# Feed-forward row vectors (biases and layer-norm gains and shifts) moved to a layer-level buffer and loaded during attention

A Trainium2 kernel in raw Bass, reviewed for correctness before it was run.

## The reference

~~~python
import numpy as np
import jax
import jax.numpy as jnp
def _softmax(x, axis=-1):
    return jax.nn.softmax(x, axis=axis)
def _gelu(x):
    return jax.nn.gelu(x, approximate=True)
def _silu(x):
    return jax.nn.silu(x)
def _sigmoid(x):
    return jax.nn.sigmoid(x)
def _layernorm(x, axis=-1, eps=1e-5):
    m = jnp.mean(x, axis=axis, keepdims=True)
    v = jnp.var(x, axis=axis, keepdims=True)
    return (x - m) / jnp.sqrt(v + eps)
def _scatter_add(tgt, idx, src, axis=0):
    return tgt.at[idx].add(src)
def _segment_sum(src, seg, n):
    return jax.ops.segment_sum(src, seg, n)
kernel_name = 'mk_adj_seq_d1_adj_512_49997e'
def setup_inputs(seed: int = 0):
    np.random.seed(seed)
    _w = jnp.asarray
    def _rec_inputs():
        import jax
        import jax.numpy as jnp
        _gk = jax.random.key(seed)
        x = -0.0005207 + 1.001 * jax.random.normal(jax.random.fold_in(_gk, 1), (4096, 512), jnp.float32)
        _w = (1.0 + jnp.arange(4096, dtype=jnp.float32)) ** -0.5
        _w = _w / _w.mean()
        _pij = jnp.clip(0.00195312 * _w[:, None] * _w[None, :], 0.0, 1.0)
        _a = jax.random.uniform(jax.random.fold_in(_gk, 2), (4096, 4096)) < _pij
        adj = _a.astype(jnp.int32)
        return x, adj
    x, adj = _rec_inputs()
    def _L0_gnn_setup():
        import jax, jax.numpy as jnp
        import numpy as np
        D_MODEL = 512
        N_HEADS = 8
        D_K = D_MODEL // N_HEADS
        D_FF = 2048
        N = 4096
        EPS = 1e-05
        def _layer_norm(x, g, b):
            mu = jnp.mean(x, axis=-1, keepdims=True)
            var = jnp.mean(jnp.square(x - mu), axis=-1, keepdims=True)
            return (x - mu) * jax.lax.rsqrt(var + EPS) * g + b
        key = jax.random.key(seed)
        ks = jax.random.split(key, 16)
        s = 1.0 / np.sqrt(D_MODEL)
        sf = 1.0 / np.sqrt(D_FF)
        inp = {'h': jax.random.normal(ks[0], (N, D_MODEL), dtype=jnp.float32), 'adj': jax.random.randint(ks[1], (N, N), 0, 2, dtype=jnp.int32), 'Wq': jax.random.uniform(ks[2], (D_MODEL, D_MODEL), jnp.float32, -s, s), 'bq': jnp.zeros((D_MODEL,), jnp.float32), 'Wk': jax.random.uniform(ks[3], (D_MODEL, D_MODEL), jnp.float32, -s, s), 'bk': jnp.zeros((D_MODEL,), jnp.float32), 'Wv': jax.random.uniform(ks[4], (D_MODEL, D_MODEL), jnp.float32, -s, s), 'bv': jnp.zeros((D_MODEL,), jnp.float32), 'Wo': jax.random.uniform(ks[5], (D_MODEL, D_MODEL), jnp.float32, -s, s), 'bo': jnp.zeros((D_MODEL,), jnp.float32), 'W1': jax.random.uniform(ks[6], (D_FF, D_MODEL), jnp.float32, -s, s), 'b1': jnp.zeros((D_FF,), jnp.float32), 'W2': jax.random.uniform(ks[7], (D_MODEL, D_FF), jnp.float32, -sf, sf), 'b2': jnp.zeros((D_MODEL,), jnp.float32), 'ln1_g': jnp.ones((D_MODEL,), jnp.float32), 'ln1_b': jnp.zeros((D_MODEL,), jnp.float32), 'ln2_g': jnp.ones((D_MODEL,), jnp.float32), 'ln2_b': jnp.zeros((D_MODEL,), jnp.float32)}
        return inp
    _L0_gnn_all = _L0_gnn_setup()
    _L0_gnn_in = {k: v for k, v in _L0_gnn_all.items() if k in ('Wq', 'bq', 'Wk', 'bk', 'Wv', 'bv', 'Wo', 'bo', 'W1', 'b1', 'W2', 'b2', 'ln1_g', 'ln1_b', 'ln2_g', 'ln2_b', )}
    del _L0_gnn_all
    return {
        "x": x,
        "adj": adj,
        "L0_gnn_Wq": _L0_gnn_in["Wq"],
        "L0_gnn_bq": _L0_gnn_in["bq"],
        "L0_gnn_Wk": _L0_gnn_in["Wk"],
        "L0_gnn_bk": _L0_gnn_in["bk"],
        "L0_gnn_Wv": _L0_gnn_in["Wv"],
        "L0_gnn_bv": _L0_gnn_in["bv"],
        "L0_gnn_Wo": _L0_gnn_in["Wo"],
        "L0_gnn_bo": _L0_gnn_in["bo"],
        "L0_gnn_W1": _L0_gnn_in["W1"],
        "L0_gnn_b1": _L0_gnn_in["b1"],
        "L0_gnn_W2": _L0_gnn_in["W2"],
        "L0_gnn_b2": _L0_gnn_in["b2"],
        "L0_gnn_ln1_g": _L0_gnn_in["ln1_g"],
        "L0_gnn_ln1_b": _L0_gnn_in["ln1_b"],
        "L0_gnn_ln2_g": _L0_gnn_in["ln2_g"],
        "L0_gnn_ln2_b": _L0_gnn_in["ln2_b"],
    }
def reference(x, adj, L0_gnn_Wq, L0_gnn_bq, L0_gnn_Wk, L0_gnn_bk, L0_gnn_Wv, L0_gnn_bv, L0_gnn_Wo, L0_gnn_bo, L0_gnn_W1, L0_gnn_b1, L0_gnn_W2, L0_gnn_b2, L0_gnn_ln1_g, L0_gnn_ln1_b, L0_gnn_ln2_g, L0_gnn_ln2_b):
    import jax
    import jax.numpy as jnp
    def _L0_gnn_ref(h, adj, Wq, bq, Wk, bk, Wv, bv, Wo, bo, W1, b1, W2, b2, ln1_g, ln1_b, ln2_g, ln2_b):
        import jax, jax.numpy as jnp
        import numpy as np
        D_MODEL = 512
        N_HEADS = 8
        D_K = D_MODEL // N_HEADS
        D_FF = 2048
        N = 4096
        EPS = 1e-05
        def _layer_norm(x, g, b):
            mu = jnp.mean(x, axis=-1, keepdims=True)
            var = jnp.mean(jnp.square(x - mu), axis=-1, keepdims=True)
            return (x - mu) * jax.lax.rsqrt(var + EPS) * g + b
        n = h.shape[0]
        mask = adj.astype(jnp.float32) + jnp.eye(n, dtype=jnp.float32)
        q = (h @ Wq.T + bq).reshape(n, N_HEADS, D_K)
        k = (h @ Wk.T + bk).reshape(n, N_HEADS, D_K)
        v = (h @ Wv.T + bv).reshape(n, N_HEADS, D_K)
        scores = jnp.einsum('nhd,mhd->hnm', q, k) / jnp.sqrt(jnp.float32(D_K))
        scores = jnp.where(mask[None, :, :] == 0, jnp.float32(-1000000000.0), scores)
        attn = jax.nn.softmax(scores, axis=-1)
        ctx = jnp.einsum('hnm,mhd->nhd', attn, v).reshape(n, D_MODEL)
        attn_out = ctx @ Wo.T + bo
        h1 = _layer_norm(h + attn_out, ln1_g, ln1_b)
        ff = jax.nn.relu(h1 @ W1.T + b1) @ W2.T + b2
        h2 = _layer_norm(h1 + ff, ln2_g, ln2_b)
        return h2
    x = _L0_gnn_ref(x, adj, L0_gnn_Wq, L0_gnn_bq, L0_gnn_Wk, L0_gnn_bk, L0_gnn_Wv, L0_gnn_bv, L0_gnn_Wo, L0_gnn_bo, L0_gnn_W1, L0_gnn_b1, L0_gnn_W2, L0_gnn_b2, L0_gnn_ln1_g, L0_gnn_ln1_b, L0_gnn_ln2_g, L0_gnn_ln2_b)
    return x
_drawn_inputs = setup_inputs
def setup_inputs(seed=0):
    import zlib
    import numpy as np
    out = dict(_drawn_inputs(seed))
    spreads = {'L0_gnn_bq': (0.0, 0.8),
     'L0_gnn_bk': (0.0, 0.8),
     'L0_gnn_bv': (0.0, 0.1),
     'L0_gnn_bo': (0.0, 0.1),
     'L0_gnn_b1': (0.0, 0.1),
     'L0_gnn_b2': (0.0, 0.1),
     'L0_gnn_ln1_g': (1.0, 0.2),
     'L0_gnn_ln1_b': (0.0, 0.1),
     'L0_gnn_ln2_g': (1.0, 0.2),
     'L0_gnn_ln2_b': (0.0, 0.1)}
    factors = {}
    for name, (base, spread) in spreads.items():
        noise = np.random.default_rng([zlib.crc32(name.encode()), seed]).standard_normal(out[name].shape)
        drawn = base * np.exp(spread * noise) if base else spread * noise
        out[name] = jnp.asarray(drawn.astype(out[name].dtype))
    for name, factor in factors.items():
        out[name] = (out[name] * factor).astype(out[name].dtype)
    return out
~~~

## The kernel before

This version passed the check below.

Parts that the change does not touch are left out, as marked.

~~~python
import numpy as np
import concourse.bass as bass
from concourse import mybir
from contextlib import ExitStack
F32 = mybir.dt.float32
F32R = mybir.dt.float32r
BF16 = mybir.dt.bfloat16
F16 = mybir.dt.float16
I32 = mybir.dt.int32
U32 = mybir.dt.uint32
ALU = mybir.AluOpType
ACT = mybir.ActivationFunctionType
AX = mybir.AxisListType
P = 128
N = 4096
D = 512
H = 8
DK = D // H
F = 2048
EPS = 1e-5
SCALE = DK ** -0.5
CD = D // P
CF = F // P
T = N // P
G = 512
NG = N // G
TG = G // P
RF = 256
NF = N // RF
TF = RF // P
CK = 2
KEYS = CK * P
MASKED = -8e9
RESET = 1e30
BANK = 512
HB = BANK // KEYS
U = H // HB
NB = 4
ROUNDS = (T * (N // KEYS) + NB - 1) // NB
IMAX = (ROUNDS + 2) * NB
B = N // P
LO = 64
HI = N // LO
REC_K, REC_ADJ, REC_REL, REC = 0, CK, 2 * CK, 3 * CK
REC_TILE = N // CK
# ... lines 46 to 49 left out
def project_and_list(nc, a, q_tab, kv_tab, rec_tab, it_index, it_reset, rounds):
    with ExitStack() as ctx:
        sb = lambda name, shape, dt=F32: ctx.enter_context(nc.sbuf_tensor(f"qkv_{name}", shape, dt))
        sem = lambda name: ctx.enter_context(nc.semaphore(f"qkv_{name}"))
        ps = lambda name, shape: ctx.enter_context(nc.psum_tensor(f"qkv_{name}", shape, F32))
# ... lines 55 to 59 left out
        HALF = B // 2
# ... lines 61 to 101 left out
        BASE = 256
        w_in, c_in = sem("w_in"), sem("c_in")
        x_in = [sem(f"x_in_{b}") for b in range(2)]
        q_out = [sem(f"q_out_{b}") for b in range(2)]
# ... lines 106 to 123 left out
        def _(sp):
            def load(t, half, n):
                src = a["adj_tab"][bass.ds(t * N, N), :].rearrange("(p b) q -> p b q", b=B)
                sp.dma_start(adj[:, n, :, :], src[:, half * HALF:(half + 1) * HALF, :]).then_inc(adj_in[n], 16)
            for n, name in enumerate(("wqT", "wkT", "wvT")):
                sp.dma_start(w[n][:, :, :], a[name].rearrange("(c p) o -> p c o", p=P)).then_inc(w_in, 16)
            sp.dma_start(bq[:, :], a["bq"]).then_inc(w_in, 16)
# ... lines 131 to 142 left out
            LATE = 4
# ... lines 144 to 158 left out
        def _(pool):
# ... lines 160 to 169 left out
            def numbers(batch):
                for i in range(TG):
                    wait_alone(pool, passed, (lo_done, batch * TG + i + 1))
                    pool.tensor_tensor(oh_n[i % 2][:, :, :], oh_lo[i % 2][:, :, :],
                                       number[:, :].unsqueeze(2).broadcast_to([P, B, LO]), ALU.mult).then_inc(number_done, 1)
            load(0, 0)
            load(1, 1)
            for dst, name in ((own, "own"), (below, "below"), (iota, "iota"), (column, "column"),
                              (iota_item, "iota_item"), (slot, "slot"), (number, "number")):
                pool.dma_start(dst[:, :], a[name]).then_inc(c_in, 16)
            pool.dma_start(tile_c[:, :, :], a["tile_c"]).then_inc(c_in, 16)
            store(0, 0)
            load(2, 0)
# ... lines 183 to 244 left out
        def _(act):
# ... lines 246 to 251 left out
            def group(g, b):
                early = isinstance(g, int) and g < 2
                if not early:
                    act.wait_ge(q_out[b], g * 8 - 8 * b)
                for c in range(CD):
                    act.wait_ge(q_sum, g * CD + c + 1)
                    act.activation(q[b][:, :, c, :], q_ps[:, c % 2, :].rearrange("p (t q) -> p t q", q=P),
                                   ACT.Identity, bias=bq[:, c:c + 1]).then_inc(q_done, 1)
                if not early:
                    act.wait_ge(kv_out[b], g * 8 - 8 * b)
                for t in range(TG):
# ... lines 263 to 276 left out
        def _(dve):
            at = 0
            def link(ins):
# ... lines 280 to 282 left out
                dve.wait_ge(chain, at)
            dve.wait_ge(c_in, 16 * 8)
            link(dve.memset(ones[:, :], 1.0))
            link(dve.memset(inside[:, :, :], 1.0))
            link(dve.memset(inside[:, :, 0:1], 0.0))
            batch_from = at
            LINKS, ROW_LINKS = 9, 8
# ... lines 290 to 297 left out
            def one_hot(batch, i):
                t, b = batch * TG + i, i % 2
                if not (isinstance(t, int) and t < 2):
                    dve.wait_ge(list_sum, t - 1)
                wide = lambda ap: ap[:, bass.ds(t * B, B)].unsqueeze(2).broadcast_to([P, B, LO])
                counted = iota[:, 0:LO].unsqueeze(1).broadcast_to([P, B, LO])
                dve.tensor_tensor(oh_lo[b][:, :, :], wide(lo), counted, ALU.is_equal).then_inc(lo_done, 1)
                dve.tensor_tensor(oh_hi[b][:, :, :], wide(hi), counted, ALU.is_equal).then_inc(hi_done, 1)
            def places(n):
# ... lines 307 to 316 left out
                link(dve.tensor_copy(total[:, bass.ds(n * TG, TG)], l_ps[:, 0, BASE + TG:BASE + 2 * TG]))
                link(dve.tensor_tensor(place[:, :, :], place[:, :, :], before[:, :].unsqueeze(2).broadcast_to([P, TG, B]), ALU.add))
                link(dve.tensor_tensor(place[:, :, :], place[:, :, :], marks, ALU.mult))
                link(dve.tensor_scalar(place_i[:, :, :], place[:, :, :], -1.0, None, op0=ALU.add))
# ... lines 321 to 327 left out
            def rows(n):
# ... lines 329 to 332 left out
                nd = node[:, tiles, :]
                col = lambda ap: ap.unsqueeze(2).broadcast_to([HI, TG, LO])
                part = lambda c: rec[:, :, :, c:c + CK]
                r4 = lambda ap: ap.rearrange("h t (r c) -> h t r c", c=CK)
                z0, z1 = r0[:, :, :], r1[:, :, :]
                link(dve.tensor_tensor(z0, slot[:, :].unsqueeze(1).broadcast_to([HI, TG, LO]), col(total[0:HI, tiles]), ALU.is_lt))
                link(dve.scalar_tensor_tensor(nd, nd, float(N // 2 + 1), z0, op0=ALU.add, op1=ALU.mult))
                link(dve.tensor_scalar(part(REC_K), r4(nd), -1.0, 0.0, op0=ALU.add, op1=ALU.max))
# ... lines 341 to 398 left out
def attend(nc, early, adj_tab, q_tab, kv_tab, rec_tab, it_index, it_reset, rounds, b_k, ctx_out, ident_in, iota_in):
    with ExitStack() as ctx:
        sb = lambda name, shape, dt=F32: ctx.enter_context(nc.sbuf_tensor(f"att_{name}", shape, dt))
        ring = lambda name, shape, dt=F32: [sb(f"{name}_{b}", shape, dt) for b in range(NB)]
        ps = lambda name, shape: ctx.enter_context(nc.psum_tensor(f"att_{name}", shape, F32))
        sem = lambda name: ctx.enter_context(nc.semaphore(f"att_{name}"))
        sems = lambda name: [sem(f"{name}_{b}") for b in range(NB)]
        ident = sb("ident", [P, P])
        iota = sb("iota", [P, P])
        bk = sb("bk", [P, CD])
# ... lines 409 to 451 left out
        HH, UH = H // 2, U // 2
        TR = 1 + CD // HB
# ... lines 454 to 470 left out
        def _(sp):
            sp.dma_start(ident[:, :], ident_in).then_inc(const_in, 16)
            sp.dma_start(iota[:, :], iota_in).then_inc(const_in, 16)
            sp.dma_start(bk[:, :], b_k).then_inc(const_in, 16)
            sp.wait_ge(s_done, 1)
            for dst, src in early:
                sp.dma_start(dst, src).then_inc(early_in, 16)
            sp.wait_ge(early_in, 16 * len(early))
        @block.gpsimd
        def _(pool):
# ... lines 481 to 535 left out
        def _(pe):
# ... lines 537 to 541 left out
            def tr(it, n):
# ... lines 543 to 550 left out
                for j in range(1 if n == 0 else HB):
                    at = ((n - 1) * HB + j) * P
                    for c in range(CK):
                        src = maskT[it.b][:, c, :] if n == 0 else kv[it.b][:, c, at:at + P]
                        mm = pe.transpose(tr_ps[:, n % 2, (j * CK + c) * P:(j * CK + c + 1) * P], src, ident[:, :])
                mm.then_inc(tr_done, 1)
            def scores(it, u):
# ... lines 558 to 560 left out
                unless_first(it, u, it.i * U + u - 1, s_read)
                for j, h in enumerate(heads(u)):
                    rows = slice(h % 2 * DK, h % 2 * DK + DK)
                    mm = pe.matmul(s_ps[:, u % 2, j * KEYS:(j + 1) * KEYS], qT[it.b][rows, h // 2, :],
                                   kT[it.b][rows, h // 2, :], start=True, stop=True)
                mm.then_inc(s_done, 1)
            def probT(it, u):
                pe.wait_ge(p_done, it.i * U + u + 1)
                unless_first(it, u, it.i * U + u - 1, pT_read)
                for n in range(HB * CK):
                    h, c = heads(u)[n // CK], n % CK
                    mm = pe.transpose(pT_ps[:, u % 2, n * P:(n + 1) * P], s[it.b][:, h, c * P:(c + 1) * P], ident[:, :])
                mm.then_inc(pT_done, 1)
            def values(it, u):
# ... lines 575 to 652 left out
        def _(dve):
# ... lines 654 to 658 left out
            STAT, MASK, MERGE = 3, CK, 1
            PER = 2 * STAT + MASK + MERGE
            AHEAD = 2 * MASK + 2 * STAT
# ... lines 662 to 675 left out
            def scores(it, u):
# ... lines 677 to 680 left out
                wait_alone(dve, passed, (s_done, it.i * U + u + 1))
                for j, h in enumerate(heads(u)):
                    ins = dve.tensor_tensor_reduce(out=s[it.b][:, h, :], in0=s_ps[:, u % 2, j * KEYS:(j + 1) * KEYS], in1=mask[it.b][:, :],
                                                   scale=1.0, scalar=-3e38, op0=ALU.add, op1=ALU.max,
                                                   accum_out=gmax[it.b][:, h:h + 1])
                ins.then_inc(s_read, 1)
            def stats(it, half, at):
                hs = slice(HH * half, HH * half + HH)
                old, new = mrun[(it.b - 1) % NB][:, hs], mrun[it.b][:, hs]
                reset = it_reset[:, bass.ds(it.i, 1)]
                dve.wait_ge(s_read, it.i * U + UH * half + UH)
                if half == 0 and not it.first:
                    dve.wait_ge(p_done, (it.i - NB + 1) * U)
                link(dve.scalar_tensor_tensor(new, old, reset, gmax[it.b][:, hs], op0=ALU.add, op1=ALU.max), at + 1)
                dve.scalar_tensor_tensor(mdiff[it.b][:, hs], old, reset, new, op0=ALU.add, op1=ALU.subtract).then_inc(chain, 1)
                link(dve.tensor_scalar(negm[it.b][:, hs], new, -SCALE, None, op0=ALU.mult), at + 3)
                dve.sem_inc(stat_done, 1)
            def merge(it, at):
                old, new = orun[(it.b - 1) % NB], orun[it.b]
                dve.wait_ge(alpha_done, it.i * 2 + 2)
                if not it.first:
                    dve.wait_ge(ctx_stored, (it.i - NB + 1) * 16)
                link(dve.tensor_tensor(new[:, :, :], old[:, :, :], alpha[it.b][:, :].unsqueeze(2).broadcast_to([P, H, DK + 1]), ALU.mult), at + 1)
                dve.wait_ge(p_done, (it.i + 1) * U)
                dve.tensor_tensor(new[:, :, DK:DK + 1], new[:, :, DK:DK + 1], gsum[it.b][:, :].unsqueeze(2), ALU.add)
                dve.wait_ge(pv_done, (it.i + 1) * U)
                dve.tensor_tensor(new[:, :, 0:DK], new[:, :, 0:DK], o_ps[:, it.b % 2, :].rearrange("p (h d) -> p h d", d=DK), ALU.add)\
                   .then_inc(o_done, 1)
                dve.wait_ge(o_done, it.i + 1)
            def step(it):
                nxt, at = it.ahead(1), it.i * PER + AHEAD
                scores(nxt, 0)
                masks(it.ahead(2), at)
                for u in range(1, UH):
                    scores(nxt, u)
                stats(nxt, 0, at + MASK)
                for u in range(UH, U):
                    scores(nxt, u)
                stats(nxt, 1, at + MASK + STAT)
                merge(it, at + MASK + 2 * STAT)
            masks(Item(0, 0), 0)
            masks(Item(0, 1), MASK)
            for u in range(U):
                scores(Item(0, 0), u)
            for half in range(2):
                stats(Item(0, 0), half, 2 * MASK + half * STAT)
            each_step(dve, step, count)
def feed_forward(nc, x_rows, ctx_rows, weights, rest, scratch, b_v, b_o, b_1, b_2, g_1, be_1, g_2, be_2, ident_in, out):
    with ExitStack() as ctx:
        sb = lambda name, shape, dt=F32: ctx.enter_context(nc.sbuf_tensor(f"ff_{name}", shape, dt))
        sem = lambda name: ctx.enter_context(nc.semaphore(f"ff_{name}"))
        ps = lambda name, shape: ctx.enter_context(nc.psum_tensor(f"ff_{name}", shape, F32))
        ident = sb("ident", [P, P])
        high = [sb(f"high_{n}", [P, CD * D if n == 0 else CD * F], F32R) for n in range(3)]
        b1 = sb("b1", [P, CF])
        bv = sb("bv", [P, CD])
        BO, G1, BE1, B2, G2, BE2 = range(6)
        vec = sb("vec", [P, 6, D])
        cx = sb("cx", [P, TF, H, DK + 1])
        rl = sb("rl", [P, TF, H])
        xr = sb("xr", [P, TF, D])
        cT = [sb(f"cT_{n}", [P, CD, RF], F32R) for n in range(2)]
        hT = [sb(f"hT_{n}", [P, CD, RF], F32R) for n in range(2)]
        h1 = [sb(f"h1_{b}", [P, TF, D]) for b in range(2)]
        RING, LAG = 3, 2
        hid = [sb(f"hid_{n}", [P, RING, BANK], F32R) for n in range(2)]
        raw = [scratch[:, b * BANK:(b + 1) * BANK] for b in range(2)]
        CONTEXT, ATTN, NORM = 3, 4, 5
        SECOND = 0
        bn = sb("bn", [P, 2, TF, 6])
        mv = sb("mv", [P, 2, TF, 2])
        rs = sb("rs", [P, 2, TF, 1])
        eps = sb("eps", [P, 1])
        zero = sb("zero", [P, 1])
        tr_ps = ps("tr_ps", [P, 2, BANK])
        wo_ps = ps("wo_ps", [P, 2, D])
        w2_ps = ps("w2_ps", [P, 2, D])
        hid_ps = ps("hid_ps", [P, 2, BANK])
        c_in, cx_in, x_in, stored = sem("c_in"), sem("cx_in"), sem("x_in"), sem("stored")
        high_done, rest_done = sem("high_done"), sem("rest_done")
        tr_done = sem("tr_done")
        xh_done, xl_done = sem("xh_done"), sem("xl_done")
        wo_done, wo_read = sem("wo_done"), sem("wo_read")
        used = sem("used")
        w2_read = sem("w2_read")
        hid_done, relu_done = sem("hid_done"), sem("relu_done")
        hh_done, hl_done = sem("hh_done"), sem("hl_done")
        h1_done, ob_done = sem("h1_done"), sem("ob_done")
        var_done, root_done = sem("var_done"), sem("root_done")
        rl_done, cn_done = sem("rl_done"), sem("cn_done")
        chain = sem("chain")
        bn_done = sem("bn_done")
        added = sem("added")
        eps_set = sem("eps_set")
        passed = sem("passed")
        block = ctx.enter_context(nc.Block())
        first = lambda g: isinstance(g, int) and g == 0
        FB = BANK // RF
        HB1 = CF // FB
        TB = CD // FB
        SLICE = CD * D
        SLICES = [(n, s) for n in range(3) for s in range(1 if n == 0 else CD * F // SLICE)]
        ready = lambda n: max(i for i, (m, _) in enumerate(SLICES) if m == n) + 1
        def each_group(engine, step):
            with engine.Fori(0, NF // 2 - 1) as pair:
                for b in range(2):
                    step(pair * 2 + (1 + b), (1 + b) % 2)
        def tr_at(g, kind):
            return g * 2 * TB + kind * TB
        def norm_at(g, kind, t):
            if kind == 0:
                return t if first(g) else (g - 1) * (2 * TF) + (TF + t)
            last = isinstance(g, int) and g == NF - 1
            return g * (2 * TF) + ((TF if last else 2 * TF) + t)
        @block.sync
        def _(sp):
            rows = lambda ap, g: ap[bass.ds(g * RF, RF), :].rearrange("(t p) f -> p t f", p=P)
            def load_cx(g):
                if not first(g):
                    wait_alone(sp, passed, (cn_done, g))
                sp.dma_start(cx[:, :, :, :].rearrange("p t h d -> p t (h d)"), rows(ctx_rows, g)).then_inc(cx_in, 16)
            def load_x(g):
                if not first(g):
                    wait_alone(sp, passed, (h1_done, g * TF))
                sp.dma_start(xr[:, :, :], rows(x_rows, g)).then_inc(x_in, 16)
            def store(g, b):
                wait_alone(sp, passed, (ob_done, (g + 1) * TF))
                sp.dma_start(rows(out, g), h1[b][:, :, :]).then_inc(stored, 16)
            load_cx(0)
            load_x(0)
            sp.dma_start(ident[:, :], ident_in).then_inc(c_in, 16)
            sp.dma_start(bv[:, :], b_v).then_inc(c_in, 16)
            sp.dma_start(b1[:, :], b_1).then_inc(c_in, 16)
            for n, v in enumerate((b_o, g_1, be_1, b_2, g_2, be_2)):
                sp.dma_start(vec[:, n, :], v.rearrange("(a o) -> a o", a=1).broadcast_to([P, D])).then_inc(c_in, 16)
            def step(g, b):
                load_cx(g + 1)
                load_x(g + 1)
                if not first(g):
                    store(g - 1, 1 - b)
            step(0, 0)
            each_group(sp, step)
            store(NF - 2, 0)
            store(NF - 1, 1)
            sp.wait_ge(stored, 16 * NF)
        @block.tensor
        def _(pe):
            pe.wait_ge(c_in, 16 * 9)
            def transposes(g, kind, src):
                for n in range(TB):
                    at = tr_at(g, kind) + n
                    if not (first(g) and kind == 0):
                        pe.wait_ge(xl_done, at - 1)
                    for j in range(FB):
                        for t in range(TF):
                            c = n * FB + j
                            mm = pe.transpose(tr_ps[:, n % 2, (j * TF + t) * P:(j * TF + t + 1) * P],
                                              src[:, t, c * P:(c + 1) * P], ident[:, :])
                    mm.then_inc(tr_done, 1)
            PASSES = ((0, 0), (1, 0), (0, 1))
            def part(n, k):
                return (high, rest)[k][n].rearrange("p (c o) -> p c o", c=CD if n < 2 else CF)
            def context(g, b):
                pe.wait_ge(cn_done, g + 1)
                transposes(g, 0, h1[b])
            def attn_rows(g):
                pe.wait_ge(xl_done, tr_at(g, 1))
                if first(g):
                    pe.wait_ge(rest_done, ready(0))
                for t in range(TF):
                    if not first(g):
                        pe.wait_ge(wo_read, g * TF + t - 1)
                    todo = [(i, l, k) for i in range(CD) for l, k in PASSES]
                    for i, l, k in todo:
                        mm = pe.matmul(wo_ps[:, t % 2, :], cT[l][:, i, t * P:(t + 1) * P], part(0, k)[:, i, :],
                                       start=(i, l, k) == todo[0], stop=(i, l, k) == todo[-1])
                    mm.then_inc(wo_done, 1)
            def hidden_rows(g, b):
                pe.wait_ge(h1_done, (g + 1) * TF)
                transposes(g, 1, h1[b])
            def hidden(g, n):
                if not (first(g) and n < 2):
                    pe.wait_ge(relu_done, g * HB1 + n - 1)
                todo = [(i, l, k) for i in range(CD) for l, k in PASSES]
                for j in range(FB):
                    f = n * FB + j
                    for i, l, k in todo:
                        mm = pe.matmul(hid_ps[:, n % 2, j * RF:(j + 1) * RF], part(1, k)[:, i, f * P:(f + 1) * P], hT[l][:, i, :],
                                       start=(i, l, k) == todo[0], stop=(i, l, k) == todo[-1])
                mm.then_inc(hid_done, 1)
            def out_rows(g, n):
                pe.wait_ge(hl_done, g * HB1 + n + 1)
                if first(g):
                    pe.wait_ge(rest_done, ready(1) + n // 2 + 1)
                for t in range(TF):
                    if n == 0 and not first(g):
                        pe.wait_ge(w2_read, (g - 1) * TF + t + 1)
                    for j in range(FB):
                        for l, k in PASSES:
                            start = n == 0 and j == 0 and (l, k) == PASSES[0]
                            stop = n == HB1 - 1 and j == FB - 1 and (l, k) == PASSES[-1]
                            mm = pe.matmul(w2_ps[:, t, :], hid[l][:, n % RING, j * RF + t * P:j * RF + (t + 1) * P],
                                           part(2, k)[:, n * FB + j, :], start=start, stop=stop)
                mm.then_inc(used, 1)
            def step(g, b):
                pe.wait_ge(xl_done, tr_at(g + 1, 0))
                if first(g):
                    pe.wait_ge(rest_done, ready(1))
                more = not (isinstance(g, int) and g == NF - 1)
                for n in range(HB1 + LAG):
                    if n < HB1:
                        hidden(g, n)
                    if n == HB1 + LAG - 1 and more:
                        hidden_rows(g + 1, 1 - b)
                    if n >= LAG:
                        out_rows(g, n - LAG)
                    if n == CONTEXT and more:
                        context(g + 1, 1 - b)
                    if n == ATTN and more:
                        attn_rows(g + 1)
            context(0, 0)
            attn_rows(0)
            hidden_rows(0, 0)
            step(0, 0)
            each_group(pe, step)
            step(NF - 1, 1)
        @block.scalar
        def _(act):
            act.wait_ge(c_in, 16 * 9)
            act.wait_ge(eps_set, 2)
            def split(i):
                n, s = SLICES[i]
                act.activation(high[n][:, s * SLICE:(s + 1) * SLICE], weights[n][:, s * SLICE:(s + 1) * SLICE], ACT.Copy)\
                   .then_inc(high_done, 1)
            assert HB1 == 2 * (len(SLICES) - ready(1))
            def transposed(g, kind):
                for n in range(TB):
                    act.wait_ge(tr_done, tr_at(g, kind) + n + 1)
                    for j in range(FB):
                        c = n * FB + j
                        bias = bv[:, c:c + 1] if kind == 0 else zero[:, :]
                        ins = act.activation((cT, hT)[kind][0][:, c, :], tr_ps[:, n % 2, j * RF:(j + 1) * RF], ACT.Identity, bias=bias)
                    ins.then_inc(xh_done, 1)
            def root(g, kind, t):
                act.wait_ge(var_done, norm_at(g, kind, t) + 1)
                act.activation(rs[:, kind, t, :], mv[:, kind, t, 1:2], ACT.Sqrt, bias=eps[:, :]).then_inc(root_done, 1)
            def hidden(g, n):
                act.wait_ge(hid_done, g * HB1 + n + 1)
                if not (first(g) and n < RING):
                    act.wait_ge(used, g * HB1 + n - RING + 1)
                if not (first(g) and n < 2):
                    act.wait_ge(hl_done, g * HB1 + n - 1)
                for j in range(FB):
                    f, cols = n * FB + j, slice(j * RF, (j + 1) * RF)
                    ins = act.activation(raw[n % 2][:, cols], hid_ps[:, n % 2, cols], ACT.Relu, bias=b1[:, f:f + 1])
                ins.then_inc(relu_done, 1)
                act.wait_ge(relu_done, g * HB1 + n + 1)
                act.activation(hid[0][:, n % RING, :], raw[n % 2], ACT.Copy).then_inc(hh_done, 1)
            def step(g, b=None):
                transposed(g, 1)
                more = not (isinstance(g, int) and g == NF - 1)
                for n in range(HB1):
                    if n % 2 == 0 and first(g):
                        split(ready(1) + n // 2)
                    hidden(g, n)
                    if n == SECOND and not first(g):
                        for t in range(TF):
                            root(g - 1, 1, t)
                    if n == CONTEXT and more:
                        transposed(g + 1, 0)
                    if n == NORM + 1 and more:
                        for t in range(TF):
                            root(g + 1, 0, t)
            split(0)
            transposed(0, 0)
            for i in range(1, ready(1)):
                split(i)
            for t in range(TF):
                root(0, 0, t)
            step(0)
            each_group(act, step)
            step(NF - 1)
            for t in range(TF):
                root(NF - 1, 1, t)
        @block.vector
        def _(dve):
            dve.memset(eps[:, :], EPS).then_inc(eps_set, 1)
            dve.memset(zero[:, :], 0.0).then_inc(eps_set, 1)
            dve.wait_ge(c_in, 16 * 9)
            CH = 3
            def split(i):
                n, s = SLICES[i]
                cols = slice(s * SLICE, (s + 1) * SLICE)
                dve.wait_ge(high_done, i + 1)
                dve.tensor_tensor(rest[n][:, cols], weights[n][:, cols], high[n][:, cols].bitcast(F32), ALU.subtract)\
                   .then_inc(rest_done, 1)
            def divide(g, b):
                cn = h1[b]
                dve.wait_ge(cx_in, g * 16 + 16)
                dve.reciprocal(rl[:, :, :], cx[:, :, :, DK]).then_inc(rl_done, 1)
                dve.wait_ge(rl_done, g + 1)
                if not (isinstance(g, int) and g < 2):
                    dve.wait_ge(stored, (g - 1) * 16)
                for t in range(TF):
                    ins = dve.tensor_tensor(cn[:, t, :].rearrange("p (h d) -> p h d", d=DK), cx[:, t, :, 0:DK],
                                            rl[:, t, :].unsqueeze(2).broadcast_to([P, H, DK]), ALU.mult)
                ins.then_inc(cn_done, 1)
            def transposed(g, kind):
                xT = (cT, hT)[kind]
                for n in range(TB):
                    dve.wait_ge(xh_done, tr_at(g, kind) + n + 1)
                    for j in range(FB):
                        c = n * FB + j
                        bias = bv[:, c:c + 1] if kind == 0 else 0.0
                        ins = dve.scalar_tensor_tensor(xT[1][:, c, :], tr_ps[:, n % 2, j * RF:(j + 1) * RF], bias,
                                                       xT[0][:, c, :].bitcast(F32), op0=ALU.add, op1=ALU.subtract)
                    ins.then_inc(xl_done, 1)
            def add_sums(g, kind, t, b):
                rows = (xr, h1[b])[kind][:, t, :]
                dve.tensor_tensor(rows, rows, vec[:, (BO, B2)[kind], :], ALU.add).then_inc(added, 1)
                dve.wait_ge(added, norm_at(g, kind, t) + 1)
                if kind == 0:
                    dve.wait_ge(wo_done, g * TF + t + 1)
                else:
                    dve.wait_ge(used, (g + 1) * HB1)
                dve.tensor_tensor(rows, rows, (wo_ps, w2_ps)[kind][:, t, :], ALU.add).then_inc((wo_read, w2_read)[kind], 1)
            def stats(g, kind, t, b):
                add_sums(g, kind, t, b)
                dve.wait_ge((wo_read, w2_read)[kind], g * TF + t + 1)
                dve.bn_stats(bn[:, kind, t, :], (xr, h1[b])[kind][:, t, :]).then_inc(bn_done, 1)
                wait_alone(dve, passed, (bn_done, norm_at(g, kind, t) + 1))
                dve.bn_aggr(mv[:, kind, t, :], bn[:, kind, t, :]).then_inc(var_done, 1)
            def norm(g, kind, t, b):
# ... lines 1014 to 1023 left out
                link(dve.tensor_scalar(rows, rows, mv[:, kind, t, 0:1], rs[:, kind, t, :], op0=ALU.subtract, op1=ALU.mult))
                link(dve.tensor_tensor(rows, rows, vec[:, gain, :], ALU.mult))
                dve.tensor_tensor(h1[b][:, t, :], rows, vec[:, shift, :], ALU.add).then_inc(done, 1)
                dve.wait_ge(done, g * TF + t + 1)
            def attn_stats(g, b):
# ... lines 1029 to 1044 left out
                    hidden(g, n)
                    if SECOND <= n < SECOND + TF and not first(g):
                        norm(g - 1, 1, n - SECOND, 1 - b)
                    if n == CONTEXT - 1 and more:
                        divide(g + 1, 1 - b)
                    if n == CONTEXT and more:
                        transposed(g + 1, 0)
                    if n == NORM and more:
                        attn_stats(g + 1, 1 - b)
                    if NORM < n <= NORM + TF and more:
                        if n == NORM + 1:
                            dve.wait_ge(tr_done, tr_at(g + 1, 1))
                        norm(g + 1, 0, n - NORM - 1, 1 - b)
            split(0)
            divide(0, 0)
            transposed(0, 0)
            for i in range(1, ready(1)):
                split(i)
            attn_stats(0, 0)
            dve.wait_ge(tr_done, tr_at(0, 1))
            for t in range(TF):
                norm(0, 0, t, 0)
            step(0, 0)
            each_group(dve, step)
            step(NF - 1, 1)
            for t in range(TF):
                stats(NF - 1, 1, t, 1)
            for t in range(TF):
                norm(NF - 1, 1, t, 1)
def layer(nc, a):
    dram = lambda name, shape, dt=F32: nc.dram_tensor(name, shape, dt, kind="Internal").ap()
    q_tab = dram("q_tab", [N, D])
    kv_tab = dram("kv_tab", [N, 2 * D])
    rec_tab = dram("rec_tab", [T * REC_TILE + P, REC], I32)
    ctx_rows = dram("ctx_rows", [N, H * (DK + 1)])
    with ExitStack() as ctx:
        sb = lambda name, shape, dt: ctx.enter_context(nc.sbuf_tensor(name, shape, dt))
        it_index = sb("it_index", [P, 2, IMAX], I32)
        it_reset = sb("it_reset", [P, IMAX], F32)
        rounds = sb("rounds", [P, 2], I32)
        project_and_list(nc, a, q_tab, kv_tab, rec_tab, it_index, it_reset, rounds)
        sizes = (("woT", CD, CD * D), ("w1T", CD, CD * F), ("w2T", CF, CF * D))
        with ExitStack() as loaded:
            w = [loaded.enter_context(nc.sbuf_tensor(f"w_{name}", [P, cols], F32)) for name, _, cols in sizes]
            early = [(raw[:, :].rearrange("p (c o) -> p c o", c=c), a[name].rearrange("(c p) o -> p c o", p=P))
                     for raw, (name, c, _) in zip(w, sizes)]
            attend(nc, early, a["adj_tab"], q_tab, kv_tab, rec_tab, it_index, it_reset, rounds, a["bk"], ctx_rows,
                   a["ident"], a["iota"])
        rest = [sb(f"rest_{name}", [P, cols], F32R) for name, _, cols in sizes]
        scratch = it_index[:, :, :].rearrange("p n i -> p (n i)").bitcast(F32)
        feed_forward(nc, a["x"], ctx_rows, w, rest, scratch, a["bv"], a["bo"], a["b1"], a["b2"], a["g1"], a["be1"],
                     a["g2"], a["be2"], a["ident"], a["out"])
def constants():
    p = np.arange(P)
    t = np.arange(T)
    own = p[:, None] * B // P == t[None, :]
    return {
        "ident": np.eye(P, dtype=np.float32),
        "iota": np.tile(np.arange(P, dtype=np.float32), (P, 1)),
        "iota_item": np.tile(np.arange(IMAX, dtype=np.float32), (P, 1)),
        "below": (p[:, None] < p[None, :]).astype(np.float32),
        "own": own.astype(np.float32),
        "column": p[:, None].astype(np.float32),
        "slot": np.arange(N).reshape(HI, LO).astype(np.float32),
        "number": (np.arange(N) - N // 2).reshape(P, B).astype(np.float16),
        "tile_c": np.tile(np.stack([t * N - 1, T * N - t * N + 1, -1 - t * P]).astype(np.float32), (HI, 1, 1)),
    }
def kernel(**inputs):
    import concourse.bacc as bacc
    from concourse.bass_utils import run_bass_kernel_spmd
    from concourse import mybir as _mybir
    given = {k.removeprefix("L0_gnn_"): np.asarray(v) for k, v in inputs.items()}
    names = {"bq": "bq", "bk": "bk", "bv": "bv", "bo": "bo", "b1": "b1", "b2": "b2",
             "g1": "ln1_g", "be1": "ln1_b", "g2": "ln2_g", "be2": "ln2_b"}
    arrays = {k: np.ascontiguousarray(given[v]) for k, v in names.items()}
    for k, v in {"wqT": "Wq", "wkT": "Wk", "wvT": "Wv", "woT": "Wo", "w1T": "W1", "w2T": "W2", "xT": "x"}.items():
        arrays[k] = np.ascontiguousarray(given[v].T)
    for k in ("bq", "bk", "bv", "b1"):
        arrays[k] = np.ascontiguousarray(arrays[k].reshape(-1, P).T)
    arrays["x"] = np.ascontiguousarray(given["x"])
    adj = given["adj"].reshape(T, P, N).transpose(0, 2, 1).reshape(T * N, P)
    arrays["adj_tab"] = np.concatenate([adj, np.zeros((1, P), adj.dtype)])
    arrays |= constants()
    nc = bacc.Bacc("TRN2", target_bir_lowering=False, num_devices=1)
    args = {k: nc.dram_tensor(f"in_{k}", v.shape, _mybir.dt.from_np(v.dtype), kind="ExternalInput").ap()
            for k, v in arrays.items()}
    args["out"] = nc.dram_tensor("out_rows", [N, D], F32, kind="ExternalOutput").ap()
    layer(nc, args)
    r = run_bass_kernel_spmd(nc, [{f"in_{k}": v for k, v in arrays.items()}], core_ids=[0])
    return r.results[0]["out_rows"]
~~~

## The change

The six broadcast row vectors that the feed-forward phase uses (`bo`, `g1`, `be1`, `b2`, `g2`, `be2`) no longer load at the start of that phase. `layer` now allocates `vec` and adds its six loads to the `early` list, so they run on the sync queue behind the weight loads while attention computes. The feed-forward phase then waits only for `ident`, `bv` and `b1` before its engines begin. This takes six 128-way broadcast DMAs off the start of the last phase.

~~~diff
--- before.py
+++ after.py
@@ -724,9 +724,9 @@
                 scores(Item(0, 0), u)
             for half in range(2):
                 stats(Item(0, 0), half, 2 * MASK + half * STAT)
             each_step(dve, step, count)
-def feed_forward(nc, x_rows, ctx_rows, weights, rest, scratch, b_v, b_o, b_1, b_2, g_1, be_1, g_2, be_2, ident_in, out):
+def feed_forward(nc, x_rows, ctx_rows, weights, rest, vec, scratch, b_v, b_1, ident_in, out):
     with ExitStack() as ctx:
         sb = lambda name, shape, dt=F32: ctx.enter_context(nc.sbuf_tensor(f"ff_{name}", shape, dt))
         sem = lambda name: ctx.enter_context(nc.semaphore(f"ff_{name}"))
         ps = lambda name, shape: ctx.enter_context(nc.psum_tensor(f"ff_{name}", shape, F32))
@@ -734,9 +734,8 @@
         high = [sb(f"high_{n}", [P, CD * D if n == 0 else CD * F], F32R) for n in range(3)]
         b1 = sb("b1", [P, CF])
         bv = sb("bv", [P, CD])
         BO, G1, BE1, B2, G2, BE2 = range(6)
-        vec = sb("vec", [P, 6, D])
         cx = sb("cx", [P, TF, H, DK + 1])
         rl = sb("rl", [P, TF, H])
         xr = sb("xr", [P, TF, D])
         cT = [sb(f"cT_{n}", [P, CD, RF], F32R) for n in range(2)]
@@ -810,10 +809,8 @@
             load_x(0)
             sp.dma_start(ident[:, :], ident_in).then_inc(c_in, 16)
             sp.dma_start(bv[:, :], b_v).then_inc(c_in, 16)
             sp.dma_start(b1[:, :], b_1).then_inc(c_in, 16)
-            for n, v in enumerate((b_o, g_1, be_1, b_2, g_2, be_2)):
-                sp.dma_start(vec[:, n, :], v.rearrange("(a o) -> a o", a=1).broadcast_to([P, D])).then_inc(c_in, 16)
             def step(g, b):
                 load_cx(g + 1)
                 load_x(g + 1)
                 if not first(g):
@@ -824,9 +821,9 @@
             store(NF - 1, 1)
             sp.wait_ge(stored, 16 * NF)
         @block.tensor
         def _(pe):
-            pe.wait_ge(c_in, 16 * 9)
+            pe.wait_ge(c_in, 16 * 3)
             def transposes(g, kind, src):
                 for n in range(TB):
                     at = tr_at(g, kind) + n
                     if not (first(g) and kind == 0):
@@ -905,9 +902,9 @@
             each_group(pe, step)
             step(NF - 1, 1)
         @block.scalar
         def _(act):
-            act.wait_ge(c_in, 16 * 9)
+            act.wait_ge(c_in, 16 * 3)
             act.wait_ge(eps_set, 2)
             def split(i):
                 n, s = SLICES[i]
                 act.activation(high[n][:, s * SLICE:(s + 1) * SLICE], weights[n][:, s * SLICE:(s + 1) * SLICE], ACT.Copy)\
@@ -965,9 +962,9 @@
         @block.vector
         def _(dve):
             dve.memset(eps[:, :], EPS).then_inc(eps_set, 1)
             dve.memset(zero[:, :], 0.0).then_inc(eps_set, 1)
-            dve.wait_ge(c_in, 16 * 9)
+            dve.wait_ge(c_in, 16 * 3)
             CH = 3
             def split(i):
                 n, s = SLICES[i]
                 cols = slice(s * SLICE, (s + 1) * SLICE)
@@ -1083,18 +1080,20 @@
         it_reset = sb("it_reset", [P, IMAX], F32)
         rounds = sb("rounds", [P, 2], I32)
         project_and_list(nc, a, q_tab, kv_tab, rec_tab, it_index, it_reset, rounds)
         sizes = (("woT", CD, CD * D), ("w1T", CD, CD * F), ("w2T", CF, CF * D))
+        vec = sb("vec", [P, 6, D], F32)
         with ExitStack() as loaded:
             w = [loaded.enter_context(nc.sbuf_tensor(f"w_{name}", [P, cols], F32)) for name, _, cols in sizes]
             early = [(raw[:, :].rearrange("p (c o) -> p c o", c=c), a[name].rearrange("(c p) o -> p c o", p=P))
                      for raw, (name, c, _) in zip(w, sizes)]
+            early += [(vec[:, n, :], a[name].rearrange("(a o) -> a o", a=1).broadcast_to([P, D]))
+                      for n, name in enumerate(("bo", "g1", "be1", "b2", "g2", "be2"))]
             attend(nc, early, a["adj_tab"], q_tab, kv_tab, rec_tab, it_index, it_reset, rounds, a["bk"], ctx_rows,
                    a["ident"], a["iota"])
         rest = [sb(f"rest_{name}", [P, cols], F32R) for name, _, cols in sizes]
         scratch = it_index[:, :, :].rearrange("p n i -> p (n i)").bitcast(F32)
-        feed_forward(nc, a["x"], ctx_rows, w, rest, scratch, a["bv"], a["bo"], a["b1"], a["b2"], a["g1"], a["be1"],
-                     a["g2"], a["be2"], a["ident"], a["out"])
+        feed_forward(nc, a["x"], ctx_rows, w, rest, vec, scratch, a["bv"], a["b1"], a["ident"], a["out"])
 def constants():
     p = np.arange(P)
     t = np.arange(T)
     own = p[:, None] * B // P == t[None, :]
~~~

## The check

The check is the build for the chip, then a run in the instruction-level simulator with its race detector on. The run must end, and the outputs must be finite and agree with the reference within bounds. The ways it can end:

A. it passes
B. a data race: two accesses to the same memory (SBUF, PSUM or DRAM) that nothing orders, a PSUM bank conflict among them
C. a semaphore race: a wait that different increments can meet, or an increment or clear that is not ordered with a wait and can change what the wait sees
D. deadlock or hang: instructions wait on each other for ever, whether the build finds the cycle, the simulator stops, or the run times out
E. NaN or inf turns up in an output or on the way
F. wrong values: finite, but they differ from the reference by more than the check allows
G. a read of memory that was never written or still holds another tile's data, or an access out of bounds
H. the build refuses the kernel: no space, an operand or instruction that the hardware rules do not allow, or a check of the builder such as low-precision accumulation
I. the chip stops the program with an error

## The review, before the run

**Order of the `vec` writes and reads.** The writers are six sync DMAs in `attend`, issued by `for dst, src in early:`. Each one does `.then_inc(early_in, 16)`. Sync then executes `sp.wait_ge(early_in, 16 * len(early))`. The list grows from 3 to 9, so the wait becomes 144 by itself and only all nine completions reach it.

The readers are the vector instructions in `add_sums` and `norm`, which run in the next block. The weights `w` already crossed from `attend` to `feed_forward` this way. There is a second path as well. Sync issues the `c_in` loads after its `early_in` wait, and the vector engine waits for `c_in` before any read. No race is found.

**Counts on `c_in`.** The remaining increments are `ident`, `bv` and `b1`, which is 3 × 16 = 48. Tensor, scalar and vector each wait for `16 * 3`. All three waits were changed, so none is left at 144 to hang. `cx_in` and `x_in` keep their own semaphores and never relied on `c_in`.

**Aliasing of `rest` and `w`.** This is the delicate part of the layout. `w` is released when `loaded` exits. `rest` is then allocated with the same sizes in the same order, and `feed_forward` still reads `w` through its old handles. The split `dve.tensor_tensor(rest[n][:, cols], weights[n][:, cols], ...)` therefore works in place, and needs `rest[n]` at the address of `w[n]`.

`vec` is allocated before `loaded` and lives in the outer stack. It moves both `w` and `rest` up by the same 12,288 bytes. Had it been allocated between them, `rest[0]` would overlap other weights. As written, the alias holds.

**Other users of `vec`'s bytes.** `project_and_list` has closed its block and freed its tensors before `vec` exists. `vec` stays allocated through `attend` and `feed_forward`, so nothing else receives its bytes. The `scratch` view lies over `it_index`, which is a separate tensor.

**Space in `feed_forward`.** `high` and `rest` take 147,456 bytes per partition and `vec` takes 12,288. The item tables take 6,248, and the remaining feed-forward tensors about 45,900. The sum is near 211,900 of about 212,800. It is tight, but `vec` only moved scope, so the total is what already built.

**Space in `attend`.** This is the only phase whose footprint grows. `w` is 73,728 bytes, the tables 6,248 and `vec` 12,288, which leaves about 120,700 for attention's tensors, against 133,000 before.

Visible uses suggest these sizes with `NB = 4`:
- `kv` and `s` at 32,768 each.
- `kT` at 16,384.
- `qT` at 8,192 and `orun` at 8,320.
- `mask`, `maskT` and a gathered adjacency at about 4,096 each.
- Constants and statistics at about 2,000.

That is close to 113,000 before the transposed-probability buffer. Two units of it add 4,096 and the total fits. Two whole items add 16,384 and it does not. The allocation lines are not shown, so this place deserves the least trust.

**Shapes and order.** The names `("bo", "g1", "be1", "b2", "g2", "be2")` match `BO, G1, BE1, B2, G2, BE2 = range(6)`. The source access pattern is the same `rearrange("(a o) -> a o", a=1).broadcast_to([P, D])` as before, on 1-D inputs of 512. The destination is `vec[:, n, :]`, `[P, D]` in fp32. Reshaped inputs such as `b1` and `bv` are not among the six.

**Call and signature.** The new signature ends `rest, vec, scratch, b_v, b_1, ident_in, out`, and the call passes arguments in that order.

**Deadlock.** Sync still waits for `s_done` ≥ 1, which the first score unit supplies without any early load. No attention engine is seen to wait on `early_in`.

**Numerics and uninitialised reads.** The arithmetic is unchanged. All six rows on all 128 partitions are written before use.

Chances: A 0.84, B 0.03, C 0.01, D 0.01, E 0.01, F 0.01, G 0.01, H 0.07, I 0.01.

Forecast: A

## The result

The version passed the check.

## Which parts matter

Each of these was run through the same check:

- the change without its part at lines 828 to 828 (from `pe.wait_ge(c_in, 16 * 9)`) of the kernel before: deadlocked ("DeadlockException: Deadlock detected! / simulate(): machine quiescent with 26 timeline(s) still parked — deadlock: /   core 0 I-4848: parked on SemWait { wait: SyncWait { sync_type: semaphore, id: 185, ant_name: Some("ff_h1_done"), wait_mode: sem_ge_imm, wait_value: Some(2), wait_reg: None }, receive_overhead_ns: 0 }")
- the change without its part at lines 909 to 969 (from `act.wait_ge(c_in, 16 * 9)`) of the kernel before: deadlocked ("DeadlockException: Deadlock detected! / simulate(): machine quiescent with 21 timeline(s) still parked — deadlock: /   core 0 I-4845: parked on SemWait { wait: SyncWait { sync_type: semaphore, id: 190, ant_name: Some("ff_cn_done"), wait_mode: sem_ge_imm, wait_value: Some(1), wait_reg: None }, receive_overhead_ns: 0 }")

## Why

**Counts on `c_in`.** This is the part of the move that the runs test. In `feed_forward`, sync now issues three loads on `c_in`: `ident`, `bv` and `b1`. The semaphore tops out at 3 × 16 = 48. Tensor, scalar and vector each wait for `16 * 3`, so all three proceed. A wait left at `16 * 9` asks for 144 and can never be met.

With the tensor wait left at 144, the run deadlocked. That wait is the first instruction of the tensor block, so tensor issues no transpose. Scalar's `transposed(0, 0)` then waits on `tr_done`, and vector's `transposed(0, 0)` waits on `xh_done`, ahead of its first `norm`. Vector has already run `divide(0, 0)`, so sync passes `load_cx(1)` and reaches `load_x(1)`. That call waits for `h1_done` ≥ 1 × TF = 2. The message prints `ff_h1_done` with value 2. Tensor's `hidden_rows(0, 0)` needs the same value, but it stands behind the stuck `c_in` wait, so the wait printed fits sync.

With the scalar and vector waits left at 144, the run also deadlocked. Vector stops before `divide(0, 0)`, which is the first to raise `cn_done`. Two places need `cn_done` ≥ 1: sync's `load_cx(1)` and tensor's `context(0, 0)`. The message does not name the engine, but its id, I-4845, lies three below the I-4848 read above as sync's, which fits `load_cx(1)`. Leaving only one of these two waits stale is not run.

**Counts on `early_in`.** The wait is `sp.wait_ge(early_in, 16 * len(early))`. It follows the list from 3 entries (48) to 9 (144), and each DMA adds 16. A literal 48 could have let sync go on before all nine loads had landed (not run).

**Order of writes and reads of `vec`.** Vector is the only reader, in `add_sums` and `norm`. Sync issues the `c_in` loads after its `early_in` wait in program order, and vector waits for all 48 before any read. The chain from the six DMAs to the reads therefore closes even without counting the end of a block. The race detector reported nothing.

**Lifetime of `vec`.** `vec = sb("vec", [P, 6, D], F32)` uses the outer stack and stands before `with ExitStack() as loaded:`. It outlives both phases. It also lies below `w`, so `rest`, allocated after `loaded` closes, should take the addresses of `w` again. The in-place `split` depends on that. If `vec` had been entered into `loaded`, its bytes would have been freed before `feed_forward` read them (not run). The allocator's rule for reusing freed bytes is not printed; the pass is consistent with this reading.

**Space.** `feed_forward` needs the same total as before, about 211,900 bytes per partition. `attend` gained 12,288 bytes, and the build accepted it. How much room is left there is not shown.

**Row order.** The names `("bo", "g1", "be1", "b2", "g2", "be2")` match `BO, G1, BE1, B2, G2, BE2 = range(6)`. The checked inputs draw these vectors at random, so a swapped pair would be expected to give wrong values (not run).

The evidence does not settle whether the move saves time. No timing is shown.

## On a chip

The pass leaves open whether the move gains time on a chip. The Trainium skill's page "DMA: Bandwidth & Descriptors" says that DMAs from all issuing engines interleave on the same 16 DMA engines, so the six broadcasts may now compete with DMAs issued during attention; nothing shown measures this.

## The review in hindsight

The forecast of A was right. The step that decided it was the count: "The remaining increments are `ident`, `bv` and `b1`, which is 3 × 16 = 48", followed by the check that "All three waits were changed, so none is left at 144 to hang." Both runs with a part left out confirm that a stale wait hangs the kernel.

The ordering argument also stands, above all the second path through sync's `early_in` wait and the `c_in` loads issued after it. It rests on printed lines alone and needs no assumption about the end of a block.

The review named the space in `attend` as the place that deserves the least trust and gave H 0.07. Most of the allocation lines for that phase are left out above, so the doubt could not be closed by reading, and the build closed it. No real flaw is seen in the steps.

## What to carry to other kernels

When loads move from one phase to another, recount the semaphore they leave and the one they join, and check every engine's wait on each. Here a `c_in` wait left at the old count, on tensor alone or on scalar and vector together, hung the kernel, and the message named a different semaphore further down the chain. A wait computed from the list, such as `16 * len(early)`, follows the change by itself, while literal counts must be hunted down one by one.
